# A change to a kernel

A Trainium2 kernel in raw Bass for eight cores. Each change is traced through the code before it is run; then its result is given, and at the end why.

## The inputs

From the reference program:

~~~python
kernel_name = 'mk_seq_preln_d1_jaxref_4096_63f434'
def setup_inputs(seed: int = 0):
    np.random.seed(seed)
    _w = jnp.asarray
    def _L0_attn_setup():
        import jax, jax.numpy as jnp
        import numpy as np
        HIDDEN = 4096
        NHQ = 32
        NHKV = 8
        HEAD_DIM = HIDDEN // NHQ
        THETA = 10000.0
        def _rope(x, theta_base):
            b, h, s, d = x.shape
            inv_freq = 1.0 / theta_base ** (jnp.arange(0, d, 2, dtype=jnp.float32)[:d // 2] / d)
            freqs = jnp.arange(s, dtype=jnp.float32)[:, None] * inv_freq[None, :]
            cos = jnp.cos(freqs).astype(x.dtype)
            sin = jnp.sin(freqs).astype(x.dtype)
            x1, x2 = (x[..., :d // 2], x[..., d // 2:])
            return jnp.concatenate([x1 * cos - x2 * sin, x2 * cos + x1 * sin], axis=-1)
        key = jax.random.key(seed)
        ks = jax.random.split(key, 5)
        std = 1.0 / np.sqrt(HIDDEN)
        x = jax.random.normal(ks[0], (2, 2048, HIDDEN), dtype=jnp.float32)
        Wq = jax.random.normal(ks[1], (HIDDEN, HIDDEN), dtype=jnp.float32) * std
        Wk = jax.random.normal(ks[2], (HIDDEN, NHKV * HEAD_DIM), dtype=jnp.float32) * std
        Wv = jax.random.normal(ks[3], (HIDDEN, NHKV * HEAD_DIM), dtype=jnp.float32) * std
        Wo = jax.random.normal(ks[4], (HIDDEN, HIDDEN), dtype=jnp.float32) * std
        return {'x': x, 'Wq': Wq, 'Wk': Wk, 'Wv': Wv, 'Wo': Wo}
    _L0_attn_in = _L0_attn_setup()
    def _L0_ffn_setup():
        import jax, jax.numpy as jnp
        import numpy as np
        LORA_R = 16
        SCALE = 16.0 / np.sqrt(16.0)
        NUM_EXPERTS = 4
        TOP_K = 2
        IN_F = 4096
        OUT_F = 4096
        key = jax.random.key(seed)
        k_x, k_a, k_b, k_r = jax.random.split(key, 4)
        x = jax.random.normal(k_x, (2, 2048, IN_F), dtype=jnp.float32)
        A = jax.random.normal(k_a, (NUM_EXPERTS, LORA_R, IN_F), dtype=jnp.float32) * (1.0 / np.sqrt(IN_F))
        B = jax.random.normal(k_b, (NUM_EXPERTS, OUT_F, LORA_R), dtype=jnp.float32) * 0.02
        Wr = jax.random.normal(k_r, (NUM_EXPERTS, IN_F), dtype=jnp.float32) * 0.02
        return {'x': x, 'A': A, 'B': B, 'Wr': Wr}
    _L0_ffn_in = _L0_ffn_setup()
    _d = {
        "L0_attn_x": _L0_attn_in["x"],
        "L0_attn_Wq": _L0_attn_in["Wq"],
        "L0_attn_Wk": _L0_attn_in["Wk"],
        "L0_attn_Wv": _L0_attn_in["Wv"],
        "L0_attn_Wo": _L0_attn_in["Wo"],
        "L0_ffn_A": _L0_ffn_in["A"],
        "L0_ffn_B": _L0_ffn_in["B"],
        "L0_ffn_Wr": _L0_ffn_in["Wr"],
    }
    _x0 = _d["L0_attn_x"]
    _d["L0_attn_x"] = jax.random.normal(jax.random.fold_in(jax.random.key(seed), 1), (8, 2048, 4096), dtype=_x0.dtype)
    del _x0
    return _d
~~~

## The kernel

This version passes the check below. Parts that the changes do not touch are left out, as marked.

~~~python
import numpy as np
import ml_dtypes
import concourse.bass as bass
import concourse.mybir as mybir
from concourse.bass_utils import run_bass_kernel_spmd
BFNP = ml_dtypes.bfloat16
F32 = mybir.dt.float32
F32R = mybir.dt.float32r
BF16 = mybir.dt.bfloat16
AX = mybir.AxisListType.X
OP = mybir.AluOpType
AF = mybir.ActivationFunctionType
NEG_SHIFT = -16.0
EPS = 1e-5
D = 4096
S = 2048
NCH = D // 128
NKV = 8
NG = 4
NT = S // 128
NE = 4
R = 16
ER = NE * R
EW = ER + NE + 1
SCL = float(1.0 / np.sqrt(128.0))
GQ = (1, 2, 3, 0)
TILES = tuple(4 * g + jl for g in range(NG) for jl in (3, 2, 1, 0))
STEPS = [(tp, j, i) for tp, j in enumerate(TILES) for i in range(j + 1)]
NSTEP = len(STEPS)
ENDS = [sum(j + 1 for j in TILES[:tp + 1]) - 1 for tp in range(NT)]
LATER = [0 if tp == 1 else 1 for tp in range(NT)]
ONES_AT = {ENDS[tp] + 3 + LATER[tp]: tp for tp in range(NT)}
OUT_AT = {ENDS[tp] + 5 + LATER[tp]: tp for tp in range(NT)}
NTICK = NSTEP + 6
def stage_units(k):
    q = [(k, "Q", h, g) for h in range(4) for g in GQ]
    if k == 0:
        return [(k, c, 0, g) for g in range(NG) for c in "KV"] + q
    return q + [(k, c, 0, g) for c in "KV" for g in range(NG)]
UNITS = [u for k in range(NKV) for u in stage_units(k)]
NU = len(UNITS)
UNIT_NO = {u: n for n, u in enumerate(UNITS)}
ROPED = [u for u in UNITS if u[1] != "V"]
ROPE_NO = {u: n for n, u in enumerate(ROPED)}
HEADS = []
for u in UNITS:
    if u[:3] not in HEADS:
        HEADS.append(u[:3])
HEAD_NO = {hd: n for n, hd in enumerate(HEADS)}
FIRST_UNIT = {hd: min(n for n, u in enumerate(UNITS) if u[:3] == hd) for hd in HEADS}
FINAL_UNIT = {hd: max(n for n, u in enumerate(UNITS) if u[:3] == hd) for hd in HEADS}
NBLK = 4 * len(HEADS)
def ropes_ready(k, g):
    need = [(k, "K", 0, gg) for gg in range(g + 1)] + [(k, "Q", h, g) for h in range(4)]
    return max(ROPE_NO[u] for u in need) + 1
def adds_of(tp):
    return max(1, TILES[tp])
ADDS_THROUGH = [sum(adds_of(t) for t in range(tp + 1)) for tp in range(NT)]
ADDS_STAGE = ADDS_THROUGH[-1]
def adds_at(step):
    k, s = divmod(step, NSTEP)
    tp, j, i = STEPS[s]
    before = ADDS_THROUGH[tp] - adds_of(tp)
    return k * ADDS_STAGE + before + max(1, i)
def blk_slot(b):
    return b if b < 8 else (b - 8) % 7
def blk_fill(b):
    return sum(1 for x in range(b + 1) if blk_slot(x) == blk_slot(b))
def unit_ticks(n):
    k, pos = divmod(n, 24)
    if n < 24 or (n < NU and pos >= 16):
        return 0, 0, 0
    if n < NU:
        return k - 1, NTICK * pos // 16, NTICK * (pos + 1) // 16
    u = n - NU
    first = 0 if u == 0 else min(NTICK, 16 + 5 * (u - 1))
    return 7, first, min(NTICK, 16 + 5 * u)
def by_dve(n):
    return 1
def evacs_dve(n):
    return sum(by_dve(m) for m in range(n))
def evacs_act(n):
    return 4 * n - evacs_dve(n)
NH = 39
NW = 3
NOUT = 8
NPU = NG * 32
def deltas_in(u):
    g, j = divmod(u, 32)
    if g == 0 or j < 2 or j > 10:
        return range(0)
    a = 0 if j == 2 else 2 + 4 * (j - 3)
    return range((g - 1) * 32 + a, (g - 1) * 32 + min(32, 2 + 4 * (j - 2)))
def build_program():
    nc = bass.Bass("TRN2", target_bir_lowering=False)
    x_d = nc.dram_tensor("x", [S, D], F32, kind="ExternalInput").ap()
    xt_d = nc.dram_tensor("xt", [NG, 32, 128, 512], F32, kind="ExternalInput").ap()
    wqkv_d = nc.dram_tensor("wqkv", [NKV, 6, 128, D], F32, kind="ExternalInput").ap()
    wo_d = nc.dram_tensor("wo", [32, 128, D], F32, kind="ExternalInput").ap()
    awr_d = nc.dram_tensor("awr", [128, NCH * EW], F32, kind="ExternalInput").ap()
    bcat_d = nc.dram_tensor("bcat", [128, D // 2], F32, kind="ExternalInput").ap()
    cost_d = nc.dram_tensor("cost", [128, S], F32, kind="ExternalInput").ap()
    sint_d = nc.dram_tensor("sint", [128, S], F32, kind="ExternalInput").ap()
    iden_d = nc.dram_tensor("iden", [128, 128], BF16, kind="ExternalInput").ap()
    idenf_d = nc.dram_tensor("idenf", [EW, EW], F32, kind="ExternalInput").ap()
    tri_d = nc.dram_tensor("tri", [128, 128], BF16, kind="ExternalInput").ap()
    out_d = nc.dram_tensor("out", [NG, 32, 128, 512], F32, kind="ExternalOutput").ap()
    wos_d = nc.dram_tensor("wos", [32, 128, D], BF16, kind="Internal").ap()
    ao_d = nc.dram_tensor("aod", [NG, 128, 28 * 512], BF16, kind="Internal").ap()
    backing_h = nc.sbuf_tensor("backing", [128, 212800], mybir.dt.uint8).__enter__()
    base_addr = nc.lookup_mloc(backing_h).addr
    def at(name, cols, dtype, off):
        size = 2 if dtype == BF16 else 4
        assert off + cols * size <= 212800 and off % 4 == 0
        return nc.alloc_sbuf_tensor_at(name, [128, cols], dtype, offset=base_addr + off)
    XQ = 131072
    EO = XQ + 28672
    KO = EO + 4096
    TO = KO + 8192
    WR = TO + 16384
    ES = WR + 14336
    RC = ES + 4096
    TT = RC + 2048
    CO = TT + 2048
    xnT = at("xnT", NG * NCH * 512, BF16, 0)
    qslot = {(0, 0): at("q_0", 2048, BF16, XQ)}
    qslot[(1, 0)] = qslot[(0, 0)]
    for par in range(2):
        for g in range(1, NG):
            qslot[(par, g)] = at(f"q{par}_{g}", 2048, BF16, XQ + 4096 * (1 + 3 * par + g - 1))
    stage_off = [XQ, XQ + 16384, 3 * 32768, 3 * 32768 + 16384]
    xs = [at(f"xs{i}", D, F32, o) for i, o in enumerate(stage_off)]
    xsn = [at(f"xsn{i}", 2 * D, BF16, o) for i, o in enumerate(stage_off)]
    ering = [at(f"e{i}", 512, BF16, EO + 1024 * i) for i in range(4)]
    kt = at("kt", S, BF16, KO)
    vt = at("vt", S, BF16, KO + 4096)
    cost = at("cost_sb", S, F32, TO)
    sint = at("sint_sb", S, F32, TO + 8192)
    wblk = [at(f"wb{i}", 1024, BF16, WR + 2048 * i if i < 7 else ES) for i in range(8)]
    esum = [at(f"esum{i}", 512, F32R, ES + 2048 * i) for i in range(3)]
    esumf = [t[:, :].bitcast(F32) for t in esum]
    rcp = [at(f"rcp{i}", 512, F32, ES + 2048 * i) for i in range(3)]
    tb = [at(f"t{i}", 512, BF16, TT + 1024 * i) for i in range(2)]
    onesf = at("onesf", 128, F32, TT)
    iden = at("iden_sb", 128, BF16, CO)
# ... lines 146 to 148 left out
    bst = at("bst", 48, F32, CO + 1280)
# ... lines 150 to 153 left out
    rstd = [small[:, 8 + i:9 + i] for i in range(2)]
    negmr = [small[:, 10 + i:11 + i] for i in range(2)]
# ... lines 156 to 165 left out
    AQ = XQ + 4096
# ... lines 167 to 180 left out
    bank = [nc.psum_tensor(f"bank{i}", [128, 512], F32).__enter__()[:, :] for i in range(8)]
    pbank, sbank, obank = bank[0:2], bank[2:4], bank[4:6]
    nbank, mbank = bank[6], bank[7]
    def obank_no(t):
        return (4, 5, 7)[t % NT % 3] if t < 7 * NT else 4 + t % 2
    def obank_of(t):
        return bank[obank_no(t)]
    def obank_before(t):
        return max([x for x in range(max(0, t - NT), t) if obank_no(x) == obank_no(t)], default=-1)
# ... lines 190 to 192 left out
    def sem(name):
        return nc.semaphore(name).__enter__()
    s_iden, s_tri, s_idf = sem("iden_in"), sem("tri_in"), sem("idenf_in")
    s_cos = [sem(f"cos{g}_in") for g in range(NG)]
    s_sin = [sem(f"sin{g}_in") for g in range(NG)]
    s_awr, s_bcat = sem("awr_in"), sem("bcat_in")
    s_xlo = [sem(f"x{i}_low_in") for i in range(4)]
    s_xhi = [sem(f"x{i}_high_in") for i in range(4)]
    s_w = [sem(f"w{i}_in") for i in range(8)]
    s_conv = [sem(f"wo_kept{i}") for i in range(4)]
    s_aod = [sem(f"ao{g}_kept") for g in range(NG)]
    s_aol = [sem(f"ao{i}_in") for i in range(2)]
    s_wol = [sem(f"wo{i}_in") for i in range(NW)]
    s_xl = [sem(f"xt{i}_in") for i in range(NOUT)]
    s_out = [sem(f"out{i}_done") for i in range(NOUT)]
    s_cv, s_bn, s_ag, s_nm = sem("consts"), sem("bnstats"), sem("bnaggr"), sem("nmean_done")
    s_ln1, s_rs = sem("lnvar"), sem("negmr_done")
    s_xna, s_xnp = sem("normed_by_act"), sem("normed_by_pool")
    s_tp, s_evd, s_eva = sem("tile_transposed"), sem("xnT_by_dve"), sem("xnT_by_act")
    s_prj, s_blk = sem("unit_done"), sem("block_used")
    s_rr, s_rope = sem("rope_products"), sem("rope_done")
    s_vT, s_vtp, s_ve = sem("vT_evac"), sem("v_transposed"), sem("v_evac")
# ... lines 215 to 224 left out
    s_dl, s_la = sem("delta_mm"), sem("delta_add")
    def qhead(k, g, hh, p0=0, p1=128):
        return qslot[(k % 2, g)][p0:p1, hh * 512:(hh + 1) * 512]
    def qtile(k, g, jl):
        return qslot[(k % 2, g)][:, :].rearrange("p (h t) -> p h t", t=512)[
            :, :, jl * 128:(jl + 1) * 128]
    def heads4(ap):
        return ap.rearrange("p (h q) -> p h q", q=128)
    def xchunk(g, ci):
        if g == NG - 1:
            return xnT[:, g * NCH * 512:(g + 1) * NCH * 512].rearrange(
                "p (j c) -> p j c", j=4)[:, :, ci * 128:(ci + 1) * 128]
        return heads4(xnT[:, (g * NCH + ci) * 512:(g * NCH + ci + 1) * 512])
    def xnT_place(n, q):
        g, jl = divmod(n, 4)
        if g == NG - 1:
            c0 = g * NCH * 512 + jl * D + q * 1024
            return heads4(xnT[:, c0:c0 + 1024])
        return xnT[:, (g * NCH + q * 8) * 512:(g * NCH + q * 8 + 8) * 512].rearrange(
            "p (a t) -> p a t", t=512)[:, :, jl * 128:(jl + 1) * 128]
    def x_fill(n):
        return (n % 4, n // 4 + 1) if n < 12 else ((0, 4), (1, 4), (3, 4), (0, 5))[n - 12]
    def xs_half(n, half):
        col = 6144 if n == 14 and not half else 4096 * half
        return xsn[x_fill(n)[0]][:, col:col + 2048]
    def act_half(n):
        return 1 if n == 14 else 0
    GATE_OPS = 18
    def tensor_program(e):
        def tile_transposes(n, q):
            src = xs_half(n, q // 2)
            if q // 2 == act_half(n):
                e.wait_ge(s_xna, n + 1)
            else:
                e.wait_ge(s_xnp, n + 1)
            if n and q < by_dve(n - 1):
                e.wait_ge(s_evd, evacs_dve(n - 1) + q + 1)
            elif n:
                e.wait_ge(s_eva, evacs_act(n - 1) + q - by_dve(n - 1) + 1)
            for c in range(8):
                m = nc.tensor.transpose(lnbank[q][:, c * 128:(c + 1) * 128],
                                        src[:, (q % 2 * 8 + c) * 128:(q % 2 * 8 + c + 1) * 128],
                                        iden[:, :])
            m.then_inc(s_tp, 1)
        def score(step):
            k, s = divmod(step, NSTEP)
            tp, j, i = STEPS[s]
            g, jl = divmod(j, 4)
            if tp % 4 == 0 and i == 0:
                e.wait_ge(s_rope, ropes_ready(k, g))
            if step >= 2:
                e.wait_ge(s_ex, step - 1)
            nc.tensor.matmul(heads4(sbank[step % 2]), kt[:, i * 128:(i + 1) * 128],
                             qtile(k, g, jl), start=True, stop=True).then_inc(s_sc, 1)
        def values(step):
            k, s = divmod(step, NSTEP)
            tp, j, i = STEPS[s]
            t = k * NT + tp
            if i == 0 and obank_before(t) >= 0:
                e.wait_ge(s_ao, obank_before(t) + 1)
# ... lines 285 to 293 left out
        def row_sums(t):
            k, tp = divmod(t, NT)
            e.wait_ge(s_es, k * ADDS_STAGE + ADDS_THROUGH[tp])
            if t:
                e.wait_ge(s_ln, t)
            nc.tensor.matmul(nbank, onesr[:, :], esum[t % 3][:, :],
                             start=True, stop=True).then_inc(s_n, 1)
        def tick(k, s):
            if s < NSTEP:
                score(k * NSTEP + s)
            if s in ONES_AT:
                row_sums(k * NT + ONES_AT[s])
            if 3 <= s < NSTEP + 3:
                values(k * NSTEP + s - 3)
        def v_transposes(n):
            k, c, hh, g = UNITS[n]
            nv = k * 4 + g
            e.wait_ge(s_vT, nv + 1)
            if nv:
                e.wait_ge(s_ve, nv)
            if k and c == "V" and g == 0:
                e.wait_ge(s_ao, k * NT)
            for a in range(4):
                m = nc.tensor.transpose(mbank_bf[:, a * 128:(a + 1) * 128],
                                        tb[nv % 2][:, a * 128:(a + 1) * 128], iden[:, :])
            m.then_inc(s_vtp, 1)
        def tick_slots(n, span):
            k, a, b = unit_ticks(n)
            at_mm = {}
            for x in range(a, b):
                at_mm.setdefault((2 * (x - a) + 1) * span // (2 * (b - a)), []).append(x)
            return k, at_mm
        def bank_free(n):
            if n < 2:
                return
            u = UNITS[n - 2]
            if u[1] == "V":
                e.wait_ge(s_vT, u[0] * 4 + u[3] + 1)
            else:
                e.wait_ge(s_rr, 3 * (ROPE_NO[u] + 1))
        def delta_pair(d):
            g, j = divmod(d, 32)
# ... lines 336 to 346 left out
        def mid_product(u):
            g, j = divmod(u, 32)
            e.wait_ge(s_d, u + 1)
            if u == 0:
                e.wait_ge(s_awr, 16)
            nc.tensor.matmul(mbank[0:EW, :], awr[:, j * EW:(j + 1) * EW], dring[u % 3][:, :],
                             start=(j == 0), stop=(j == 31)).then_inc(s_mid, 1)
        def shift_product(g):
            e.wait_ge(s_hb, g + 1)
            if g == 0:
                e.wait_ge(s_ve, 4 * NKV)
            else:
                e.wait_ge(s_me, g)
            nc.tensor.matmul(mbank, onesb[:, :], dring[(g * 32) % 3][:, :],
                             start=True, stop=True).then_inc(s_shm, 1)
        def column_sums():
            e.wait_ge(s_ln, NKV * NT)
            for ci in range(NCH):
                m = nc.tensor.matmul(nbank[:, 0:EW], onesb[:, :], awr[:, ci * EW:(ci + 1) * EW],
                                     start=(ci == 0), stop=(ci == NCH - 1))
            m.then_inc(s_cs, 1)
# ... lines 368 to 399 left out
        for n, (k, c, hh, g) in enumerate(UNITS):
# ... lines 401 to 407 left out
            for ci in range(NCH):
                b = 4 * hd + ci // 8
                if first and ci % 8 == 0:
                    e.wait_ge(s_w[blk_slot(b)], 16 * blk_fill(b))
                m = nc.tensor.matmul(heads4(pbank[n % 2]),
                                     wblk[blk_slot(b)][:, (ci % 8) * 128:(ci % 8 + 1) * 128],
                                     xchunk(g, ci), start=(ci == 0), stop=(ci == NCH - 1))
                if ci == NCH - 1:
                    m.then_inc(s_prj, 1)
                elif final and ci % 8 == 7:
                    m.then_inc(s_blk, 1)
                for s in at_mm.get(ci, ()):
                    tick(ka, s)
                if ci % 4 == 3 and n < 6:
                    tile_transposes(4 + 2 * n + ci // 16, ci % 16 // 4)
                if ci == 15 and n and UNITS[n - 1][1] == "V":
                    v_transposes(n - 1)
        for u in range(NPU):
            g, j = divmod(u, 32)
            ka, at_mm = tick_slots(NU + u, 27 if u == 0 else 32)
            dl = list(deltas_in(u))
            if u >= 2:
# ... lines 430 to 435 left out
            for ci in range(NCH):
                if j == 0 and ci == 28:
                    e.wait_ge(s_ao, 7 * NT + 4 * (g + 1))
                src = aoT[g % 2][:, ci * 512:(ci + 1) * 512] if ci < 28 else qhead(7, g, ci - 28)
                m = nc.tensor.matmul(pbank[u % 2], wob[u % NW][:, ci * 128:(ci + 1) * 128], src,
# ... lines 441 to 463 left out
        mid_product(NPU - 1)
        token_stats(NG - 1)
        gmid_transposes(NG - 1)
        for d in range(96, 128, 2):
            delta_pair(d)
    def scalar_program(e):
        def normalise(n):
            p = n % 2
            b = x_fill(n)[0]
            e.wait_ge(s_ag, n + 1)
            nc.scalar.activation(lnv[p], agg[p][:, 1:2], AF.Ln,
                                 bias=cvals[:, 0:1]).then_inc(s_ln1, 1)
            e.wait_ge(s_ln1, 2 * n + 1)
            if n >= 2:
                e.wait_ge(s_xnp, n - 1)
            nc.scalar.activation(rstd[p], lnv[p], AF.Exp,
                                 scale=cvals[:, 1:2]).then_inc(s_ln1, 1)
            e.wait_ge(s_ln1, 2 * n + 2)
            e.wait_ge(s_nm, n + 1)
            nc.scalar.activation(negmr[p], nmean[p], AF.Identity, scale=rstd[p]).then_inc(s_rs, 1)
            e.wait_ge(s_rs, n + 1)
            a = act_half(n)
            nc.scalar.activation(xs_half(n, a), xs[b][:, a * 2048:(a + 1) * 2048], AF.Identity,
                                 bias=negmr[p], scale=rstd[p]).then_inc(s_xna, 1)
        def evac_xnT(n):
            for q in range(by_dve(n), 4):
                e.wait_ge(s_tp, 4 * n + q + 1)
                nc.scalar.activation(xnT_place(n, q), heads4(lnbank[q]), AF.Identity).then_inc(s_eva, 1)
        def evac_vT(n):
            k, c, hh, g = UNITS[n]
            nv = k * 4 + g
            e.wait_ge(s_prj, n + 1)
            if k == 0:
                e.wait_ge(s_rope, ROPE_NO[(0, "K", 0, g)] + 1)
            else:
                e.wait_ge(s_rope, ROPE_NO[(k, "K", 0, NG - 1)] + 1)
            if nv >= 2:
                e.wait_ge(s_vtp, nv - 1)
            nc.scalar.activation(tb[nv % 2][:, :], pbank[n % 2], AF.Identity).then_inc(s_vT, 1)
        def evac_v(n):
            k, c, hh, g = UNITS[n]
            nv = k * 4 + g
            e.wait_ge(s_vtp, nv + 1)
            if k:
                e.wait_ge(s_pv, k * NSTEP)
            nc.scalar.activation(vt[:, g * 512:(g + 1) * 512], mbank_bf[:, 0:512],
                                 AF.Identity).then_inc(s_ve, 1)
        def exponentials(step):
            e.wait_ge(s_sc, step + 1)
            if step >= 4:
                e.wait_ge(s_pv, step - 3)
                e.wait_ge(s_es, adds_at(step - 4))
            nc.scalar.activation(ering[step % 4][:, :], sbank[step % 2], AF.Exp,
                                 bias=cvals[:, 3:4], scale=cvals[:, 2:3]).then_inc(s_ex, 1)
        def inverse_sums(t):
            e.wait_ge(s_n, t + 1)
            nc.scalar.activation(rcp[t % 3][:, :], nbank, AF.Ln).then_inc(s_ln, 1)
            e.wait_ge(s_ln, t + 1)
            nc.scalar.activation(rcp[t % 3][:, :], rcp[t % 3][:, :], AF.Exp, scale=-1.0).then_inc(s_rcp, 1)
        def tick(k, s):
            if s < NSTEP:
                exponentials(k * NSTEP + s)
            if s in ONES_AT:
                inverse_sums(k * NT + ONES_AT[s])
# ... lines 528 to 540 left out
        def evac_mid(g):
            e.wait_ge(s_mid, 32 * (g + 1))
            if g:
                e.wait_ge(s_st, g)
            nc.scalar.activation(midsb[0:EW, :], mbank[0:EW, :], AF.Identity).then_inc(s_me, 1)
        def gate_rows(g):
            e.wait_ge(s_gv, GATE_OPS * g + 4)
            nc.scalar.activation(gsm[:, 16:20], gsm[:, 12:16], AF.Ln,
                                 bias=cvals[:, 0:1]).then_inc(s_gr, 1)
            e.wait_ge(s_gr, 2 * g + 1)
            nc.scalar.activation(gsm[:, 20:24], gsm[:, 16:20], AF.Exp,
                                 scale=cvals[:, 1:2]).then_inc(s_gr, 1)
            e.wait_ge(s_gv, GATE_OPS * g + 13)
            nc.scalar.activation(gsm[:, 64:80], gsm[:, 48:64], AF.Exp).then_inc(s_gx, 1)
        def evac_gmidT(g):
            e.wait_ge(s_gt, g + 1)
            if g:
                e.wait_ge(s_dl, 32 * g)
            nc.scalar.activation(gmidT[:, :], dbank[3], AF.Identity).then_inc(s_gte, 1)
        e.wait_ge(s_cv, 8)
        nc.scalar.activation(small[:, 17:18], onec, AF.Ln)
        for n in range(NT):
            normalise(n)
            if n:
                evac_xnT(n - 1)
            if n in (8, 12):
                evac_vT(UNIT_NO[(0, "V", 0, (n - 8) // 4)])
            if n in (9, 13):
                evac_v(UNIT_NO[(0, "V", 0, (n - 9) // 4)])
        evac_xnT(NT - 1)
        evac_vT(UNIT_NO[(0, "V", 0, 2)])
        evac_v(UNIT_NO[(0, "V", 0, 2)])
        evac_vT(UNIT_NO[(0, "V", 0, 3)])
        for n in range(8, NU):
            k, a, b = unit_ticks(n)
            half = (a + b) // 2
            for s in range(a, half):
                tick(k, s)
            if UNITS[n - 1][1] == "V":
                evac_v(n - 1)
            for s in range(half, b):
                tick(k, s)
            if UNITS[n][1] == "V":
# ... lines 584 to 604 left out
        square(NPU - 1)
        evac_mid(NG - 1)
        gate_rows(NG - 1)
        evac_gmidT(NG - 1)
    def vector_program(e):
        def stats(n):
            p = n % 2
            b, fill = x_fill(n)
            e.wait_ge(s_xlo[b], 16 * fill)
            if n:
                e.wait_ge(s_ag, n)
            for su in range(8):
                if su == 4:
                    e.wait_ge(s_xhi[b], 16 * fill)
                nc.vector.bn_stats(bst[:, 6 * su:6 * (su + 1)],
                                   xs[b][:, 512 * su:512 * (su + 1)]).then_inc(s_bn, 1)
            e.wait_ge(s_bn, 8 * (n + 1))
            if n >= 2:
                e.wait_ge(s_rs, n - 1)
            nc.vector.bn_aggr(agg[p], bst[:, :]).then_inc(s_ag, 1)
            e.wait_ge(s_ag, n + 1)
            nc.vector.tensor_scalar(nmean[p], agg[p][:, 0:1], -1.0, 0.0,
                                    OP.mult, OP.add).then_inc(s_nm, 1)
        def evac_xnT(n, q):
            e.wait_ge(s_tp, 4 * n + q + 1)
            nc.vector.tensor_copy(xnT_place(n, q), heads4(lnbank[q])).then_inc(s_evd, 1)
        def rope_cos(n):
# ... lines 632 to 635 left out
            if k == 0 and c == "K":
                e.wait_ge(s_cos[g], 16)
                e.wait_ge(s_sin[g], 16)
            if no:
                e.wait_ge(s_rope, no)
            if k == 0 and c == "K" and g:
                e.wait_ge(s_vtp, g)
            elif (k == 0 and hh == 0 and g == GQ[0]) or (k and c == "Q" and hh == 0 and g == GQ[0]):
                e.wait_ge(s_vtp, 4 * k if k else 4)
            nc.vector.tensor_tensor(tb[0][:, :], pbank[n % 2], cost[:, c0:c0 + 512],
                                    OP.mult).then_inc(s_rr, 1)
        def rope_sin(n, lo, hi):
            c0 = UNITS[n][3] * 512
            nc.vector.tensor_tensor(tb[1][lo:lo + 64, :], pbank[n % 2][hi:hi + 64, :],
                                    sint[hi:hi + 64, c0:c0 + 512], OP.mult).then_inc(s_rr, 1)
        def rope_add(n):
            k, c, hh, g = UNITS[n]
            no = ROPE_NO[UNITS[n]]
            c0 = g * 512
            if c == "K":
                dst = kt[:, c0:c0 + 512]
                if k:
                    e.wait_ge(s_sc, k * NSTEP)
            else:
                dst = qhead(k, g, hh)
                if g == 0 and k:
                    e.wait_ge(s_aod[0], 16 * k)
                elif g and k >= 2:
                    e.wait_ge(s_aod[g], 16 * (k - 1))
            e.wait_ge(s_rr, 3 * (no + 1))
            nc.vector.tensor_tensor(dst, tb[0][:, :], tb[1][:, :], OP.add).then_inc(s_rope, 1)
        def rope(n):
            rope_cos(n)
            rope_sin(n, 0, 64)
            rope_sin(n, 64, 0)
            rope_add(n)
        def rope_part(n, part):
            if part == 0:
                rope_cos(n)
            elif part == 1:
                rope_sin(n, 0, 64)
            elif part == 2:
                rope_sin(n, 64, 0)
            elif part == 3:
                rope_add(n)
        def accumulate(step):
# ... lines 682 to 686 left out
            if i == j:
                nc.vector.tensor_tensor(heads4(er[:, :]), heads4(er[:, :]),
                                        tri[:, :].unsqueeze(1).broadcast_to([128, 4, 128]),
                                        OP.mult).then_inc(s_tri_v, 1)
                e.wait_ge(s_tri_v, t + 1)
            if i == 0 and j:
# ... lines 693 to 697 left out
            elif i == 1:
                nc.vector.tensor_tensor(esum[t % 3][:, :], ering[(step - 1) % 4][:, :], er[:, :],
                                        OP.add).then_inc(s_es, 1)
            else:
                e.wait_ge(s_es, adds_at(step) - 1)
                nc.vector.tensor_tensor(esum[t % 3][:, :], esumf[t % 3], er[:, :],
                                        OP.add).then_inc(s_es, 1)
        def attention_out(t):
            k, tp = divmod(t, NT)
            g, jl = divmod(TILES[tp], 4)
            e.wait_ge(s_rcp, t + 1)
            e.wait_ge(s_pv, k * NSTEP + ENDS[tp] + 1)
            nc.vector.tensor_tensor(qtile(k, g, jl), heads4(obank_of(t)), heads4(rcp[t % 3][:, :]),
                                    OP.mult).then_inc(s_ao, 1)
        def tick(k, s):
            if s in OUT_AT:
                attention_out(k * NT + OUT_AT[s])
            if s < NSTEP:
                accumulate(k * NSTEP + s)
        def residual(u):
            hs = h[u % NH]
            e.wait_ge(s_xl[u % NOUT], 16 * (u // NOUT + 1))
            e.wait_ge(s_wo, u + 1)
            nc.vector.tensor_tensor(hs[:, :], pbank[u % 2], hs[:, :], OP.add).then_inc(s_h, 1)
        def cast_first(g):
            u = g * 32
            e.wait_ge(s_h, u + 1)
            if u >= 3:
                e.wait_ge(s_mid, u - 2)
                e.wait_ge(s_sq, u - 2)
            else:
                e.wait_ge(s_aod[1], 16 * 7)
                e.wait_ge(s_aod[2], 16 * 7)
                e.wait_ge(s_aod[3], 16 * 7)
            nc.vector.tensor_copy(dring[u % 3][:, :], h[u % NH][:, :]).then_inc(s_hb, 1)
        def shift_copy(g):
            e.wait_ge(s_shm, g + 1)
            nc.vector.tensor_copy(shift[:, :], mbank).then_inc(s_sh, 1)
            e.wait_ge(s_sh, g + 1)
        def centre(u):
            e.wait_ge(s_h, u + 1)
            if u >= 3:
                e.wait_ge(s_mid, u - 2)
                e.wait_ge(s_sq, u - 2)
            elif u:
                e.wait_ge(s_vtp, 4 * NKV)
            nc.vector.tensor_tensor(dring[u % 3][:, :], h[u % NH][:, :], shift[:, :],
                                    OP.subtract).then_inc(s_d, 1)
        def gates(g):
# ... lines 747 to 753 left out
            def row(c):
                return gsm[:, c:c + 4]
            def row3(c, shape):
                return row(c).unsqueeze(2).broadcast_to(shape)
            def grid(c):
                return gsm[:, c:c + 16].rearrange("p (t v) -> p t v", v=NE)
# ... lines 760 to 762 left out
            nc.vector.tensor_scalar(row(0).unsqueeze(2), mt[:, :, EW - 1:EW], 1.0 / D, 0.0,
                                    OP.mult, OP.add).then_inc(s_gv, 1)
            nc.vector.tensor_scalar(row(4), nbank[:, 4 * EW:4 * EW + 4], 1.0 / D, 0.0,
                                    OP.mult, OP.add).then_inc(s_gv, 1)
            e.wait_ge(s_gv, n0 + 2)
            nc.vector.tensor_tensor(row(8), row(0), row(0), OP.mult).then_inc(s_gv, 1)
            e.wait_ge(s_gv, n0 + 3)
            nc.vector.tensor_tensor(row(12), row(4), row(8), OP.subtract).then_inc(s_gv, 1)
            nc.vector.tensor_tensor(tm, csum[:, 0:EW - 1].unsqueeze(1).broadcast_to(sums),
                                    row3(0, sums), OP.mult).then_inc(s_gv, 1)
            e.wait_ge(s_gv, n0 + 5)
            nc.vector.tensor_tensor(cm, mt[:, :, 0:EW - 1], tm, OP.subtract).then_inc(s_gv, 1)
            e.wait_ge(s_gv, n0 + 6)
            e.wait_ge(s_gr, 2 * g + 2)
            nc.vector.tensor_tensor(cm, cm, row3(20, sums), OP.mult).then_inc(s_gv, 1)
            e.wait_ge(s_gv, n0 + 7)
            nc.vector.tensor_reduce(row(24), lg, AX, OP.max).then_inc(s_gv, 1)
            e.wait_ge(s_gv, n0 + 8)
            nc.vector.tensor_tensor(grid(32), lg, row3(24, four), OP.is_equal).then_inc(s_gv, 1)
            e.wait_ge(s_gv, n0 + 9)
            nc.vector.scalar_tensor_tensor(grid(32), grid(32), -1e30, lg,
                                           OP.mult, OP.add).then_inc(s_gv, 1)
            e.wait_ge(s_gv, n0 + 10)
            nc.vector.tensor_reduce(row(28), grid(32), AX, OP.max).then_inc(s_gv, 1)
            e.wait_ge(s_gv, n0 + 11)
            nc.vector.tensor_tensor(grid(80), lg, row3(28, four), OP.is_ge).then_inc(s_gv, 1)
            nc.vector.tensor_tensor(grid(48), lg, row3(24, four), OP.subtract).then_inc(s_gv, 1)
            e.wait_ge(s_gv, n0 + 13)
            e.wait_ge(s_gx, g + 1)
            nc.vector.tensor_tensor(grid(96), grid(64), grid(80), OP.mult).then_inc(s_gv, 1)
            e.wait_ge(s_gv, n0 + 14)
            nc.vector.tensor_reduce(row(112), grid(96), AX, OP.add).then_inc(s_gv, 1)
            e.wait_ge(s_gv, n0 + 15)
            nc.vector.reciprocal(row(116), row(112)).then_inc(s_gv, 1)
            e.wait_ge(s_gv, n0 + 16)
            nc.vector.scalar_tensor_tensor(grid(96), grid(96), 4.0, row3(116, four),
                                           OP.mult, OP.mult).then_inc(s_gv, 1)
            e.wait_ge(s_gv, n0 + 17)
            if g:
                e.wait_ge(s_gt, g)
            nc.vector.tensor_tensor(
                gmid[:, :].rearrange("p (t a r) -> p t a r", t=4, a=NE),
                cm[:, :, 0:ER].rearrange("p t (a r) -> p t a r", r=R),
                grid(96).unsqueeze(3).broadcast_to([128, 4, NE, R]), OP.mult).then_inc(s_gv, 1)
        def add_delta(d):
            hs = h[d % NH]
            e.wait_ge(s_dl, d + 1)
            nc.vector.tensor_tensor(hs[:, :], dbank[d % 4], hs[:, :], OP.add).then_inc(s_la, 1)
        nc.vector.memset(onesf[:, :], 1.0).then_inc(s_cv, 1)
        nc.vector.memset(onesb[:, :], 1.0 / 128.0).then_inc(s_cv, 1)
# ... lines 813 to 819 left out
        e.wait_ge(s_cv, 8)
        for n in range(NT):
            stats(n)
            if n:
                for q in range(by_dve(n - 1)):
                    evac_xnT(n - 1, q)
            if n in (6, 10, 15):
                rope(UNIT_NO[(0, "K", 0, (n - 6) // 4)])
        for q in range(by_dve(NT - 1)):
            evac_xnT(NT - 1, q)
        rope(UNIT_NO[(0, "K", 0, 3)])
        e.wait_ge(s_tri, 16)
        for n in range(8, NU):
            k, a, b = unit_ticks(n)
            for s in range(a, b):
                tick(k, s)
                if n % 24:
                    rope_part(n - 1, s - a)
            if UNITS[n][1] != "V" and (n < 24 or n % 24 >= 15):
                rope(n)
        for u in range(NPU):
            g, j = divmod(u, 32)
# ... lines 842 to 856 left out
            if u == 31:
                e.wait_ge(s_cs, 1)
                nc.vector.tensor_scalar(csum[:, :], nbank[:, 0:EW], 128.0, 0.0,
                                        OP.mult, OP.add).then_inc(s_csd, 1)
        gates(NG - 1)
        for d in range(96, 128):
            add_delta(d)
    def sync_program(e):
        def load_x(n):
            b, fill = x_fill(n)
            prev = max([m for m in range(n) if x_fill(m)[0] == b], default=-1)
            if prev >= 0:
                e.wait_ge(s_tp, 4 * prev + 2)
            e.dma_start(xs[b][:, 0:2048], x_d[n * 128:(n + 1) * 128, 0:2048]).then_inc(s_xlo[b], 16)
            if prev >= 0:
                e.wait_ge(s_tp, 4 * prev + 4)
            e.dma_start(xs[b][:, 2048:4096],
                        x_d[n * 128:(n + 1) * 128, 2048:4096]).then_inc(s_xhi[b], 16)
        def load_tables(g):
            cols = slice(g * 512, (g + 1) * 512)
            e.dma_start(cost[:, cols], cost_d[:, cols]).then_inc(s_cos[g], 16)
            e.dma_start(sint[:, cols], sint_d[:, cols]).then_inc(s_sin[g], 16)
        def load_wo(u):
            buf = u % NW
            if u == 0:
                e.wait_ge(s_rope, len(ROPED))
                for i in range(4):
                    e.wait_ge(s_conv[i], 16 * 32)
            elif u == 2:
                e.wait_ge(s_prj, UNIT_NO[(7, "V", 0, 2)] + 1)
            elif u >= NW:
                e.wait_ge(s_wo, u - NW + 1)
            e.dma_start(wob[buf][:, :], wos_d[u % 32:u % 32 + 1, :, :]).then_inc(s_wol[buf], 16)
        def load_ao(g):
            if g == 0:
                e.wait_ge(s_prj, UNIT_NO[(7, "V", 0, 0)] + 1)
            elif g == 1:
                e.wait_ge(s_prj, NU)
            else:
                e.wait_ge(s_wo, 32 * (g - 1))
            e.wait_ge(s_aod[g], 16 * 7)
            e.dma_start(aoT[g % 2][:, :], ao_d[g:g + 1, :, :]).then_inc(s_aol[g % 2], 16)
        def load_xt(u):
            g, j = divmod(u, 32)
            if u < NH:
                e.wait_ge(s_prj, h_free[u] + 1)
            else:
                e.wait_ge(s_out[(u - NH) % NOUT], 16 * ((u - NH) // NOUT + 1))
            if u >= NOUT:
                e.wait_ge(s_h, u - NOUT + 1)
            e.dma_start(h[u % NH][:, :], xt_d[g:g + 1, j:j + 1, :, :]).then_inc(s_xl[u % NOUT], 16)
        def store(d):
            g, j = divmod(d, 32)
            e.wait_ge(s_la, d + 1)
            if d >= NOUT:
                e.wait_ge(s_out[d % NOUT], 16 * (d // NOUT))
            e.dma_start(out_d[g:g + 1, j:j + 1, :, :], h[d % NH][:, :]).then_inc(s_out[d % NOUT], 16)
# ... lines 914 to 923 left out
        for k in range(7):
            for g in range(NG):
                e.wait_ge(s_ao, k * NT + 4 * (g + 1))
                e.dma_start(ao_d[g:g + 1, :, k * 2048:(k + 1) * 2048],
                            qslot[(k % 2, g)][:, :]).then_inc(s_aod[g], 16)
# ... lines 929 to 946 left out
            store(d)
        for i in range(NOUT):
            e.wait_ge(s_out[i], 16 * (NPU // NOUT))
    def gpsimd_program(e):
        def normalise(n):
            p = n % 2
            a = 1 - act_half(n)
            e.wait_ge(s_rs, n + 1)
            if n == 14:
                e.wait_ge(s_xna, n + 1)
            nc.gpsimd.tensor_scalar(xs_half(n, a), xs[x_fill(n)[0]][:, a * 2048:(a + 1) * 2048],
                                    rstd[p], negmr[p], OP.mult, OP.add).then_inc(s_xnp, 1)
        conv = 0
        for b in range(NBLK):
            hd, q = divmod(b, 4)
            k, c, hh = HEADS[hd]
            col = {"Q": hh, "K": 4, "V": 5}[c]
            if b >= 8:
                prev = b - 8 if b < 15 else b - 7
                phd, pq = divmod(prev, 4)
                if pq == 3:
                    e.wait_ge(s_prj, FINAL_UNIT[HEADS[phd]] + 1)
                else:
                    e.wait_ge(s_blk, 3 * phd + pq + 1)
            if b < 8:
                buf, fill = x_fill(b)
                e.wait_ge(s_xhi[buf], 16 * fill)
            e.dma_start(wblk[blk_slot(b)][:, :],
                        wqkv_d[k:k + 1, col:col + 1, :, q * 1024:(q + 1) * 1024]
                        ).then_inc(s_w[blk_slot(b)], 16)
            if b < 8:
                normalise(b)
            if b == 7:
                for n in range(8, NT):
                    normalise(n)
            if b >= 32 and conv < 128:
                j, cq = divmod(conv, 4)
                if conv >= 4:
                    e.wait_ge(s_conv[conv % 4], 16 * (conv // 4))
                e.dma_start(wos_d[j:j + 1, :, cq * 1024:(cq + 1) * 1024],
                            wo_d[j:j + 1, :, cq * 1024:(cq + 1) * 1024]
                            ).then_inc(s_conv[conv % 4], 16)
                conv += 1
        for i in (1, 2, 3):
            e.wait_ge(s_aod[i], 16 * 7)
        e.dma_start(awr[:, :], awr_d[:, :]).then_inc(s_awr, 16)
        for u in range(NPU):
            g, j = divmod(u, 32)
            if j:
                e.wait_ge(s_sq, u + 1)
                if 31 * g + j - 1:
                    e.wait_ge(s_ss, 31 * g + j - 1)
                nc.gpsimd.tensor_tensor(ssq[:, :], ssq[:, :], sq[:, :], OP.add).then_inc(s_ss, 1)
            if u == 30:
                e.wait_ge(s_pv, NKV * NSTEP)
                e.wait_ge(s_es, NKV * ADDS_STAGE)
                e.dma_start(bcat[:, :], bcat_d[:, :]).then_inc(s_bcat, 16)
    with nc.Block() as block:
        @block.tensor
        def _(e):
            tensor_program(e)
        @block.scalar
        def _(e):
            scalar_program(e)
        @block.vector
        def _(e):
            vector_program(e)
        @block.sync
        def _(e):
            sync_program(e)
        @block.gpsimd
        def _(e):
            gpsimd_program(e)
# ... lines 1020 to 1035 left out
def column_blocks(w):
    n = w.shape[1] // 128
    return np.ascontiguousarray(
        w.reshape(NCH, 128, n, 128).transpose(2, 1, 0, 3).reshape(n, 128, D))
# ... lines 1040 to 1078 left out
~~~

## The check

Each version is built for the chip and then run in the instruction-level simulator with its race detector on. The run must end, and the outputs must be finite and agree with the reference within bounds. A version can fail by a data race, a semaphore race, a deadlock, NaN or inf, wrong values, a read of memory that it has not written, or a refusal by the build. The simulator fills memory that was never written with NaN and refuses most reads of bytes that still belong to an earlier tile.

## Change 1, to the kernel above

~~~diff
--- before.py
+++ after.py
@@ -35,7 +35,7 @@
 def stage_units(k):
     q = [(k, "Q", h, g) for h in range(4) for g in GQ]
     if k == 0:
-        return [(k, c, 0, g) for g in range(NG) for c in "KV"] + q
+        return [(k, c, 0, g) for g in range(NG) for c in "KVQ"] + q[4:]
     return q + [(k, c, 0, g) for c in "KV" for g in range(NG)]
 UNITS = [u for k in range(NKV) for u in stage_units(k)]
 NU = len(UNITS)
@@ -50,6 +50,7 @@
 FIRST_UNIT = {hd: min(n for n, u in enumerate(UNITS) if u[:3] == hd) for hd in HEADS}
 FINAL_UNIT = {hd: max(n for n, u in enumerate(UNITS) if u[:3] == hd) for hd in HEADS}
 NBLK = 4 * len(HEADS)
+NW0 = 12
 def ropes_ready(k, g):
     need = [(k, "K", 0, gg) for gg in range(g + 1)] + [(k, "Q", h, g) for h in range(4)]
     return max(ROPE_NO[u] for u in need) + 1
@@ -63,7 +64,9 @@
     before = ADDS_THROUGH[tp] - adds_of(tp)
     return k * ADDS_STAGE + before + max(1, i)
 def blk_slot(b):
-    return b if b < 8 else (b - 8) % 7
+    return b if b < NW0 else (b - NW0) % 7
+def blk_before(b):
+    return b - NW0 if b < NW0 + 7 else b - 7
 def blk_fill(b):
     return sum(1 for x in range(b + 1) if blk_slot(x) == blk_slot(b))
 def unit_ticks(n):
@@ -128,15 +131,17 @@
     for par in range(2):
         for g in range(1, NG):
             qslot[(par, g)] = at(f"q{par}_{g}", 2048, BF16, XQ + 4096 * (1 + 3 * par + g - 1))
-    stage_off = [XQ, XQ + 16384, 3 * 32768, 3 * 32768 + 16384]
-    xs = [at(f"xs{i}", D, F32, o) for i, o in enumerate(stage_off)]
-    xsn = [at(f"xsn{i}", 2 * D, BF16, o) for i, o in enumerate(stage_off)]
+    HB = [XQ, XQ + 8192, XQ + 16384] + [3 * 32768 + 8192 * i for i in range(4)]
+    xs = [at(f"xs{i}", 2048, F32, o) for i, o in enumerate(HB)]
+    xsn = [at(f"xsn{i}", 4096, BF16, o) for i, o in enumerate(HB)]
+    qtmp = [at(f"qtmp{g}", 512, BF16, XQ + 24576 + 1024 * g) for g in range(NG - 1)]
     ering = [at(f"e{i}", 512, BF16, EO + 1024 * i) for i in range(4)]
     kt = at("kt", S, BF16, KO)
     vt = at("vt", S, BF16, KO + 4096)
     cost = at("cost_sb", S, F32, TO)
     sint = at("sint_sb", S, F32, TO + 8192)
-    wblk = [at(f"wb{i}", 1024, BF16, WR + 2048 * i if i < 7 else ES) for i in range(8)]
+    wblk = [at(f"wb{i}", 1024, BF16, o) for i, o in enumerate(
+        [WR + 2048 * i for i in range(7)] + [ES, ES + 2048, RC, EO, EO + 2048])]
     esum = [at(f"esum{i}", 512, F32R, ES + 2048 * i) for i in range(3)]
     esumf = [t[:, :].bitcast(F32) for t in esum]
     rcp = [at(f"rcp{i}", 512, F32, ES + 2048 * i) for i in range(3)]
@@ -196,9 +201,9 @@
     s_cos = [sem(f"cos{g}_in") for g in range(NG)]
     s_sin = [sem(f"sin{g}_in") for g in range(NG)]
     s_awr, s_bcat = sem("awr_in"), sem("bcat_in")
-    s_xlo = [sem(f"x{i}_low_in") for i in range(4)]
-    s_xhi = [sem(f"x{i}_high_in") for i in range(4)]
-    s_w = [sem(f"w{i}_in") for i in range(8)]
+    s_x = [sem(f"x{i}_in") for i in range(7)]
+    s_q0 = sem("q0_moved")
+    s_w = [sem(f"w{i}_in") for i in range(NW0)]
     s_conv = [sem(f"wo_kept{i}") for i in range(4)]
     s_aod = [sem(f"ao{g}_kept") for g in range(NG)]
     s_aol = [sem(f"ao{i}_in") for i in range(2)]
@@ -242,21 +247,22 @@
             return heads4(xnT[:, c0:c0 + 1024])
         return xnT[:, (g * NCH + q * 8) * 512:(g * NCH + q * 8 + 8) * 512].rearrange(
             "p (a t) -> p a t", t=512)[:, :, jl * 128:(jl + 1) * 128]
-    def x_fill(n):
-        return (n % 4, n // 4 + 1) if n < 12 else ((0, 4), (1, 4), (3, 4), (0, 5))[n - 12]
+    LAST8 = (0, 1, 2, 5, 6, 0, 1, 2)
+    def hb_of(m):
+        return LAST8[m - 24] if m >= 24 else m % 7
+    def hb_before(m):
+        return max([x for x in range(m) if hb_of(x) == hb_of(m)], default=-1)
+    def hb_fill(m):
+        return sum(1 for x in range(m + 1) if hb_of(x) == hb_of(m))
     def xs_half(n, half):
-        col = 6144 if n == 14 and not half else 4096 * half
-        return xsn[x_fill(n)[0]][:, col:col + 2048]
-    def act_half(n):
-        return 1 if n == 14 else 0
+        return xsn[hb_of(2 * n + half)][:, 0:2048]
+    def xs_in(n, half):
+        return xs[hb_of(2 * n + half)]
     GATE_OPS = 18
     def tensor_program(e):
         def tile_transposes(n, q):
             src = xs_half(n, q // 2)
-            if q // 2 == act_half(n):
-                e.wait_ge(s_xna, n + 1)
-            else:
-                e.wait_ge(s_xnp, n + 1)
+            e.wait_ge(s_xnp if q // 2 else s_xna, n + 1)
             if n and q < by_dve(n - 1):
                 e.wait_ge(s_evd, evacs_dve(n - 1) + q + 1)
             elif n:
@@ -272,6 +278,8 @@
             g, jl = divmod(j, 4)
             if tp % 4 == 0 and i == 0:
                 e.wait_ge(s_rope, ropes_ready(k, g))
+                if k == 0 and g < NG - 1:
+                    e.wait_ge(s_q0, g + 1)
             if step >= 2:
                 e.wait_ge(s_ex, step - 1)
             nc.tensor.matmul(heads4(sbank[step % 2]), kt[:, i * 128:(i + 1) * 128],
@@ -418,8 +426,9 @@
                     m.then_inc(s_blk, 1)
                 for s in at_mm.get(ci, ()):
                     tick(ka, s)
-                if ci % 4 == 3 and n < 6:
-                    tile_transposes(4 + 2 * n + ci // 16, ci % 16 // 4)
+                if n < 9 and (n % 3 * NCH + ci) % 6 == 5:
+                    no = (n % 3 * NCH + ci) // 6
+                    tile_transposes(4 * (n // 3 + 1) + no // 4, no % 4)
                 if ci == 15 and n and UNITS[n - 1][1] == "V":
                     v_transposes(n - 1)
         for u in range(NPU):
@@ -469,7 +478,6 @@
     def scalar_program(e):
         def normalise(n):
             p = n % 2
-            b = x_fill(n)[0]
             e.wait_ge(s_ag, n + 1)
             nc.scalar.activation(lnv[p], agg[p][:, 1:2], AF.Ln,
                                  bias=cvals[:, 0:1]).then_inc(s_ln1, 1)
@@ -482,8 +490,7 @@
             e.wait_ge(s_nm, n + 1)
             nc.scalar.activation(negmr[p], nmean[p], AF.Identity, scale=rstd[p]).then_inc(s_rs, 1)
             e.wait_ge(s_rs, n + 1)
-            a = act_half(n)
-            nc.scalar.activation(xs_half(n, a), xs[b][:, a * 2048:(a + 1) * 2048], AF.Identity,
+            nc.scalar.activation(xs_half(n, 0), xs_in(n, 0)[:, :], AF.Identity,
                                  bias=negmr[p], scale=rstd[p]).then_inc(s_xna, 1)
         def evac_xnT(n):
             for q in range(by_dve(n), 4):
@@ -563,15 +570,16 @@
             normalise(n)
             if n:
                 evac_xnT(n - 1)
+            if n in (7, 11):
+                evac_vT(UNIT_NO[(0, "V", 0, (n - 7) // 4)])
             if n in (8, 12):
-                evac_vT(UNIT_NO[(0, "V", 0, (n - 8) // 4)])
-            if n in (9, 13):
-                evac_v(UNIT_NO[(0, "V", 0, (n - 9) // 4)])
+                evac_v(UNIT_NO[(0, "V", 0, (n - 8) // 4)])
         evac_xnT(NT - 1)
         evac_vT(UNIT_NO[(0, "V", 0, 2)])
         evac_v(UNIT_NO[(0, "V", 0, 2)])
         evac_vT(UNIT_NO[(0, "V", 0, 3)])
-        for n in range(8, NU):
+        evac_v(UNIT_NO[(0, "V", 0, 3)])
+        for n in range(12, NU):
             k, a, b = unit_ticks(n)
             half = (a + b) // 2
             for s in range(a, half):
@@ -609,15 +617,15 @@
     def vector_program(e):
         def stats(n):
             p = n % 2
-            b, fill = x_fill(n)
-            e.wait_ge(s_xlo[b], 16 * fill)
             if n:
                 e.wait_ge(s_ag, n)
-            for su in range(8):
-                if su == 4:
-                    e.wait_ge(s_xhi[b], 16 * fill)
-                nc.vector.bn_stats(bst[:, 6 * su:6 * (su + 1)],
-                                   xs[b][:, 512 * su:512 * (su + 1)]).then_inc(s_bn, 1)
+            for half in range(2):
+                m = 2 * n + half
+                e.wait_ge(s_x[hb_of(m)], 16 * hb_fill(m))
+                for su in range(4 * half, 4 * half + 4):
+                    nc.vector.bn_stats(bst[:, 6 * su:6 * (su + 1)],
+                                       xs_in(n, half)[:, 512 * (su % 4):512 * (su % 4 + 1)]
+                                       ).then_inc(s_bn, 1)
             e.wait_ge(s_bn, 8 * (n + 1))
             if n >= 2:
                 e.wait_ge(s_rs, n - 1)
@@ -640,8 +648,10 @@
                 e.wait_ge(s_rope, no)
             if k == 0 and c == "K" and g:
                 e.wait_ge(s_vtp, g)
-            elif (k == 0 and hh == 0 and g == GQ[0]) or (k and c == "Q" and hh == 0 and g == GQ[0]):
-                e.wait_ge(s_vtp, 4 * k if k else 4)
+            elif k == 0 and c == "Q" and hh == 0:
+                e.wait_ge(s_vtp, g + 1)
+            elif k and c == "Q" and hh == 0 and g == GQ[0]:
+                e.wait_ge(s_vtp, 4 * k)
             nc.vector.tensor_tensor(tb[0][:, :], pbank[n % 2], cost[:, c0:c0 + 512],
                                     OP.mult).then_inc(s_rr, 1)
         def rope_sin(n, lo, hi):
@@ -656,8 +666,12 @@
                 dst = kt[:, c0:c0 + 512]
                 if k:
                     e.wait_ge(s_sc, k * NSTEP)
+            elif k == 0 and hh == 0 and g < NG - 1:
+                dst = qtmp[g][:, :]
             else:
                 dst = qhead(k, g, hh)
+                if k == 0 or (k == 1 and g == NG - 1):
+                    e.wait_ge(s_q0, NG - 1)
                 if g == 0 and k:
                     e.wait_ge(s_aod[0], 16 * k)
                 elif g and k >= 2:
@@ -823,13 +837,17 @@
             if n:
                 for q in range(by_dve(n - 1)):
                     evac_xnT(n - 1, q)
-            if n in (6, 10, 15):
+            if n in (6, 10, 14):
                 rope(UNIT_NO[(0, "K", 0, (n - 6) // 4)])
+            if n in (8, 12):
+                rope(UNIT_NO[(0, "Q", 0, (n - 8) // 4)])
         for q in range(by_dve(NT - 1)):
             evac_xnT(NT - 1, q)
+        rope(UNIT_NO[(0, "Q", 0, 2)])
         rope(UNIT_NO[(0, "K", 0, 3)])
+        rope(UNIT_NO[(0, "Q", 0, 3)])
         e.wait_ge(s_tri, 16)
-        for n in range(8, NU):
+        for n in range(12, NU):
             k, a, b = unit_ticks(n)
             for s in range(a, b):
                 tick(k, s)
@@ -863,15 +881,14 @@
             add_delta(d)
     def sync_program(e):
         def load_x(n):
-            b, fill = x_fill(n)
-            prev = max([m for m in range(n) if x_fill(m)[0] == b], default=-1)
-            if prev >= 0:
-                e.wait_ge(s_tp, 4 * prev + 2)
-            e.dma_start(xs[b][:, 0:2048], x_d[n * 128:(n + 1) * 128, 0:2048]).then_inc(s_xlo[b], 16)
-            if prev >= 0:
-                e.wait_ge(s_tp, 4 * prev + 4)
-            e.dma_start(xs[b][:, 2048:4096],
-                        x_d[n * 128:(n + 1) * 128, 2048:4096]).then_inc(s_xhi[b], 16)
+            for half in range(2):
+                m = 2 * n + half
+                prev = hb_before(m)
+                if prev >= 0:
+                    e.wait_ge(s_tp, 4 * (prev // 2) + 2 + 2 * (prev % 2))
+                e.dma_start(xs_in(n, half)[:, :],
+                            x_d[n * 128:(n + 1) * 128, half * 2048:(half + 1) * 2048]
+                            ).then_inc(s_x[hb_of(m)], 16)
         def load_tables(g):
             cols = slice(g * 512, (g + 1) * 512)
             e.dma_start(cost[:, cols], cost_d[:, cols]).then_inc(s_cos[g], 16)
@@ -950,35 +967,35 @@
     def gpsimd_program(e):
         def normalise(n):
             p = n % 2
-            a = 1 - act_half(n)
             e.wait_ge(s_rs, n + 1)
-            if n == 14:
-                e.wait_ge(s_xna, n + 1)
-            nc.gpsimd.tensor_scalar(xs_half(n, a), xs[x_fill(n)[0]][:, a * 2048:(a + 1) * 2048],
-                                    rstd[p], negmr[p], OP.mult, OP.add).then_inc(s_xnp, 1)
+            nc.gpsimd.tensor_scalar(xs_half(n, 1), xs_in(n, 1)[:, :], rstd[p], negmr[p],
+                                    OP.mult, OP.add).then_inc(s_xnp, 1)
         conv = 0
         for b in range(NBLK):
             hd, q = divmod(b, 4)
             k, c, hh = HEADS[hd]
             col = {"Q": hh, "K": 4, "V": 5}[c]
-            if b >= 8:
-                prev = b - 8 if b < 15 else b - 7
+            if b >= NW0:
+                prev = blk_before(b)
                 phd, pq = divmod(prev, 4)
                 if pq == 3:
                     e.wait_ge(s_prj, FINAL_UNIT[HEADS[phd]] + 1)
                 else:
                     e.wait_ge(s_blk, 3 * phd + pq + 1)
-            if b < 8:
-                buf, fill = x_fill(b)
-                e.wait_ge(s_xhi[buf], 16 * fill)
+            if b < NW0:
+                e.wait_ge(s_x[hb_of(b)], 16 * hb_fill(b))
             e.dma_start(wblk[blk_slot(b)][:, :],
                         wqkv_d[k:k + 1, col:col + 1, :, q * 1024:(q + 1) * 1024]
                         ).then_inc(s_w[blk_slot(b)], 16)
-            if b < 8:
-                normalise(b)
-            if b == 7:
-                for n in range(8, NT):
+            if b < NW0 and b % 2:
+                normalise(b // 2)
+            if b == NW0 - 1:
+                for n in range(NW0 // 2, NT):
                     normalise(n)
+                for g in range(NG - 1):
+                    e.wait_ge(s_rope, ROPE_NO[(0, "Q", 0, g)] + 1)
+                    e.wait_ge(s_tp, 4 * NT)
+                    nc.gpsimd.tensor_copy(qhead(0, g, 0), qtmp[g][:, :]).then_inc(s_q0, 1)
             if b >= 32 and conv < 128:
                 j, cq = divmod(conv, 4)
                 if conv >= 4:
~~~

### Trace

1. The hunks, in order.
 - `stage_units`: stage 0 becomes K, V, Q head 0 per group, then heads 1 to 3.
 - `NW0 = 12`, `blk_slot`, `blk_before`: twelve first weight slots.
 - Layout: seven 8 KiB half buffers `HB`, three `qtmp` buffers, five extra `wblk` slots over ES, RC and EO.
 - Semaphores: `s_x[7]` and `s_q0` replace `s_xlo` and `s_xhi`; `s_w` grows to 12.
 - `hb_of`, `hb_before`, `hb_fill` replace `x_fill`; `act_half` goes.
 - Tensor: `s_q0` wait in `score`; tile transposes spread over units 0 to 8, one per six matmuls.
 - Scalar: `evac_vT` at n 7 and 11, `evac_v` at 8 and 12, one `evac_v` after the loop, main loop from 12.
 - Vector: stats by halves, ropes at 6, 8, 10, 12, 14 and three after; head-0 Q goes to `qtmp`.
 - Sync: `load_x` by halves. GpSimd: paced weight loads, `normalise` at odd b, three copies to `qhead`.

2. Unit order. Stage 0 is K0=0, V0=1, Q0=2, K1=3, V1=4, Q1=5, K2=6, V2=7, Q2=8, K3=9, V3=10, Q3=11, then 12 more units. `ROPED` runs K0, Q0, K1, Q1, K2, Q2, K3, Q3. The vector calls are n=6 K0, 8 Q0, 10 K1, 12 Q1, 14 K2, then Q2, K3, Q3, the same order.

3. Weight slots. Blocks 0 to 11 take slots 0 to 11. Block 12 takes slot 0 after block 0, block 18 slot 6 after block 6, and block 19 slot 0 after `b - 7` = 12. Slots 7 to 11 are filled once, with V's last block and Q head 0. Could `ering` or `esum` overwrite them while unit 11 reads? The first exponential waits on `s_sc`, which a score in unit 24 raises. The Trainium skill says MATMULs complete in program order, so unit 11 has finished by then.

4. Half buffers. HB0 to HB2 end at XQ+24576 and `qtmp` ends at XQ+27648, inside 28672. HB3 to HB6 are group 3 of `xnT`, one per tile 12 to 15. The last m in HB3 is 17 (tile 8), in HB4 18 (tile 9), in HB5 27 (tile 13), in HB6 28 (tile 14). Tile 14's evacuations into HB5 wait for `s_tp` above 56, after tile 13's transposes, and tile 15's into HB6 come after tile 14's. Each overwrite is ordered. Reloads wait on the right half: m=27 has prev 19 and waits 4*9+4=40; m=29 has prev 24 and waits 50; m=31 has prev 26 and waits 54.

5. `qtmp`. It is written by `rope_add` and copied by GpSimd after `s_rope` and `s_tp` 64, SBUF to SBUF, which that engine may do. `qtmp` overlaps `q1_3`; `if k == 0 or (k == 1 and g == NG - 1): e.wait_ge(s_q0, NG - 1)` covers it. The direct write of Q3 over HB1 takes the same wait.

6. `tb` sharing. Q0 waits `s_vtp` 1 before overwriting V0's `tb[0]`; K1 waits 1; Q1 waits 2. `evac_vT` of V1 waits for `s_rope` 3, K1's add, and Q1's rope cannot start until V1 is transposed. Ordered.

7. Progress through the first round. The tile transpose number is `(n % 3 * NCH + ci) // 6`.
 - Unit 0 issues numbers 0 to 4 (tile 4, tile 5 q0).
 - Unit 1 issues 5 to 9 (to tile 6 q1).
 - Unit 2 issues 10 at ci 1, 11 at ci 7, 12 at ci 13, 13 at ci 19, 14 at ci 25, 15 at ci 31.

 In unit 2, `if ci == 15 and n and UNITS[n - 1][1] == "V"` calls `v_transposes(1)`, which waits `s_vT` 1. Scalar at n=7 does `normalise(7)`, `evac_xnT(6)`, then `evac_vT`. `evac_xnT(6)` needs `s_tp` 28, tile 6 q3, issued at ci 7. That precedes ci 15, so `s_vT` arrives and unit 2 goes on.

8. Second round. In unit 5 the call at ci 15 waits `s_vT` 2. Scalar at n=11 needs only `evac_xnT(10)`, that is `s_tp` 44, issued at ci 7 of unit 5. `normalise(11)` needs stats of m=22 and 23, loaded after `s_tp` 32 and 34, both past. The round completes. Stats of tile 12 need m=25 after `s_tp` 46, at ci 19, which PE reaches.

9. Third round: is V2's evacuation placed the same way? Scalar has `if n in (7, 11)`, so V2 has no place in the loop. After the loop come `evac_xnT(NT - 1)` and only then `evac_vT(UNIT_NO[(0, "V", 0, 2)])`. Unit 8 is Q2, preceded by unit 7 = (0, "V", 0, 2). Its transposes are:
 - ci 1: (64+1)//6=10, tile 14 q2.
 - ci 7: tile 14 q3.
 - ci 13: 77//6=12, tile 15 q0, raising `s_tp` to 61.
 - ci 19: 83//6=13, tile 15 q1, which would raise it to 62.

 Between ci 13 and ci 19 falls ci 15, with `v_transposes(7)`: nv = 2, so `e.wait_ge(s_vT, nv + 1)` wants 3.

10. Who raises `s_vT` to 3? Only `evac_vT` does, on the scalar engine; V0 and V1 make 2. The next call is V2's, queued behind `evac_xnT(15)`. With `by_dve` 1 that runs q = 1, 2, 3 and starts with `e.wait_ge(s_tp, 4 * n + q + 1)` = 62. `s_tp` stands at 61, raised only by `m.then_inc(s_tp, 1)` in `tile_transposes`, and the sole remaining calls are at ci 19, 25 and 31 of unit 8, behind the blocked wait. PE waits on scalar for `s_vT` 3; scalar waits on PE for `s_tp` 62. In the earlier version all tile transposes ended in unit 5 and V2's call fell in unit 6, so the scalar order was harmless there.

11. Can another engine break the cycle? Vector can take tile 15 q0 with `s_tp` 61, then rope Q2 needs unit 8's `s_prj`. GpSimd stops at the `s_rope` or `s_tp` 64 waits. Neither touches `s_vT` or `s_tp`. The prefix up to here has no earlier block: unit 8's bank waits for K2's rope at n=14, which needs `s_prj` 7 and `s_vtp` 2, both met. Lines 401 to 407 are left out and carry some of the waits at a unit's start; no wait there could release this pair.

12. Weighing. Slots, half buffers, `qtmp`, and `tb` close on printed waits. The mutual wait in unit 8 follows from program order on the two queues and constant counts, so every schedule meets it before any output is stored. Forecast: the run stops with tensor waiting for `s_vT` 3 and scalar for `s_tp` 62.

Verdict before the run: it deadlocks (chance of passing: 4 in 100).

### Result

The version deadlocked.

~~~text
DeadlockException: Deadlock detected!
simulate(): machine quiescent with 5 timeline(s) still parked — deadlock:
  Core 0: PE waits for ACT, ACT waits for PE.
  Core 0: PE is stuck at I-1081 (EventSemaphore, just before kernel.py:325): vT_evac (Sem177) is 2 and must be >= 3. ACT I-17808 (Activation, kernel.py:509) would add 1, but comes 9 instructions after I-17799, where ACT is stuck; 29 more instructions would add to it.
  Core 0: ACT is stuck at I-17799 (EventSemaphore, just before kernel.py:498): tile_transposed (Sem170) is 61 and must be >= 62. PE I-1100 (Matmult, kernel.py:271) would add 1, but comes 19 instructions after I-1081, where PE is stuck; 2 more instructions would add to it.
  Core 0: SP is stuck at I-29935 (EventSemaphore, just before kernel.py:944): ao_done (Sem188) is 0 and must be >= 4. DVE I-23793 (TensorTensor, kernel.py:724) would add 1, but comes 154 instructions after I-23639, where DVE is stuck; 127 more instructions would add to it.
  Core 0: PL is stuck at I-31083 (EventSemaphore, just before kernel.py:998): tile_transposed (Sem170) is 61 and must be >= 64. PE I-1100 (Matmult, kernel.py:271) would add 1, but comes 19 instructions after I-1081, where PE is stuck; 2 more instructions would add to it.
  Core 0: DVE is stuck at I-23639 (EventSemaphore, just before kernel.py:655): unit_done (Sem173) is 8 and must be >= 9. PE I-1122 (Matmult, kernel.py:420) would add 1, but comes 41 instructions after I-1081, where PE is stuck; 183 more instructions would add to it.
~~~

## Trying a fix

Steps 9 and 10 found this. PE is parked at `vT_evac` 2, wanting 3; ACT is parked at `tile_transposed` 61, wanting 62, ahead of V2's `evac_vT`. That call must precede `evac_xnT(15)`: iteration 15 has room, since its `evac_xnT(14)` needs only 60.

~~~diff
--- before.py
+++ after.py
@@ -571,10 +571,9 @@
             if n:
                 evac_xnT(n - 1)
-            if n in (7, 11):
+            if n in (7, 11, 15):
                 evac_vT(UNIT_NO[(0, "V", 0, (n - 7) // 4)])
             if n in (8, 12):
                 evac_v(UNIT_NO[(0, "V", 0, (n - 8) // 4)])
         evac_xnT(NT - 1)
-        evac_vT(UNIT_NO[(0, "V", 0, 2)])
         evac_v(UNIT_NO[(0, "V", 0, 2)])
         evac_vT(UNIT_NO[(0, "V", 0, 3)])
~~~

At n = 15 `(n - 7) // 4` is 2. V2's call needs `s_prj` 8, `s_rope` 5 and `s_vtp` 1, all reachable before unit 8's ci 15, so `s_vT` reaches 3 and ci 19 follows. `tb[0]` stays ordered: K2's add comes before, and Q2 waits for `s_vtp` 3. V3 needs `s_rope` 7, ahead of Q3's rope. The risk left is a race or a wait in the later stages that the block hid. Chance of passing: 80 in 100.

The patched version passed the check.

The pass confirms the cure: the patch moves one call, adds no wait and keeps the whole change. It does not over-order the queues, since `s_tp` 62 comes only after ci 15, behind PE's wait for `s_vT` 3. No second fault showed in the simulator; the patched version was not run on a chip. "That call must precede `evac_xnT(15)`" is too strong: holding `v_transposes(7)` back past ci 31 would also break the cycle. No other printed place needs mending.

## Why change 1 failed

The rule comes from the code and the message: each queue halts at an unmet wait, so a wait placed between two pieces of one queue's work must be answerable from the pieces already issued. Before the change, tile 15's four transposes all fell in unit 5 (`4 + 2 * n + ci // 16`), which there is V2's own unit, ahead of the wait at ci 15 of unit 6. A chip would hang also, since the same waits stay unmet.

The trace in hindsight. The verdict was right. Steps 9 and 10 decided it, and both hold: `s_tp` 61 after ci 13, `s_vT` 3 wanted at ci 15, and scalar held at 62.

Step 1 counts five extra `wblk` slots, but only four are new: the slot at `ES` was there before. Step 11 depended in part on left-out lines at a unit's start; the parked instructions settle that nothing stopped sooner. The closures of steps 3 to 6 are supported by the patched version's pass.

To carry over. When a change spreads one engine's work over later loop trips, list for each wait placed between two pieces of that work the engine that answers it, and check that its queue does not first wait for a later piece; do it for the last round separately, where the calls are written outside the loop.
